# Two residual, layer-normed graph layers: adjacency aggregation, then masked attention

A Trainium2 kernel in raw Bass, and a series of changes to it. Each change is traced through the code, then its result is given.

The kernel first forms h = item · w_item + b_item in SBUF, then walks blocks of 512 rows: VectorE turns adjacency tiles, TensorE contracts them with h and adds x · w_user, ScalarE applies the ReLU, and the residual, layer norm and attention scores follow. Edge masks, normalised rows and scores go to DRAM scratch, and a second pass over blocks of 1024 rows computes the masked attention sums in PSUM and normalises them into `out`. Each engine runs its own program, and hand-placed semaphores order every hand-over between engines and DMA queues. The eight PSUM banks carry several names each (`h_banks`, `ps_setup`, `acc1`, `ps_out` and others), so a bank changes its use from phase to phase. The asserts make `NC` even and a multiple of 5, and `load_t` covers at most 96 steps, so `NC` is 10 and `HALVES` is 20.

## The inputs

The reference program's inputs, by name, type and shape:

~~~text
x: float32 [10000, 128]
adj: float32 [10000, 10000]
L0_gnn_item_feat: float32 [10000, 128]
L0_gnn_W_item: float32 [128, 128]
L0_gnn_b_item: float32 [128]
L0_gnn_W_user: float32 [128, 128]
L0_gnn_b_user: float32 [128]
L1_gnn_W: float32 [128, 128]
L1_gnn_a: float32 [256, 1]
~~~

## The kernel

This version passes the check below. Parts that the changes do not touch are left out, as marked.

~~~python
from contextlib import ExitStack
import concourse.bass as bass
from concourse import mybir
ALU = mybir.AluOpType
ACT = mybir.ActivationFunctionType
F32 = mybir.dt.float32
U8 = mybir.dt.uint8
U32 = mybir.dt.uint32
AX_X = mybir.AxisListType.X
P = 128
D = 128
Q = 32
A = P // Q
IB = 512
TPB = IB // P
SB = 2 * IB
SPC = 8
LN_EPS = 1e-5
SLOPE = 0.2
F_CAP = 75.0
EMPTY = 1e-18
LOWEST = -3.0e38
def resnorm_two_graph_layers(nc, x, adj, item, w_item, b_item, w_user, b_user, w_att, a_att, out):
    N = x.shape[0]
    NB = N // IB
    TAIL = N - NB * IB
    TG = -(-TAIL // Q)
    TW = TG * Q
    STEPS = -(-N // P)
    WIN = STEPS * Q
    BASE = [0, WIN, 2 * WIN, N - WIN]
    DUP = 3 * WIN - BASE[3]
    NC = -(-STEPS // SPC)
    LS = STEPS - (NC - 1) * SPC
    NP = NB * IB + IB
    HC = NC // 2
    RAW = 5
    HG = IB // Q // 2
    PW = 2 * SPC * Q
    UPB = NC
    HALVES = 2 * NC
    NK = (NB + 1) // 2
    KW = IB + TAIL
    TZ = D + 2
    OD = D + 1
    SG = 4
    SGROUPS = -(-STEPS // SG)
    S1 = 64
    SPLIT = STEPS - 2 * SPC
    ITEM_GROUPS = [(0,), (1,), (2,)] + [(c, c + 1) for c in range(3, NC - 1, 2)] + [(NC - 1,)]
    WB = IB // 4
    assert NC % 2 == 0 and NB % 2 == 1 and UPB % RAW == 0 and 0 < DUP < P and TG > HG and NK == NC
    assert TAIL == 2 * P + 16 and S1 % SG == 0 and BASE[3] + S1 * Q <= NB * IB and BASE[3] + Q * Q <= (NB - 2) * IB
    def steps_of(c):
        return SPC if c < NC - 1 else LS
    with ExitStack() as ctx:
        def sb(name, shape, dt=F32):
            return ctx.enter_context(nc.sbuf_tensor(name, shape, dt))
        def sem(name):
            return ctx.enter_context(nc.semaphore(name))
        mask_dram = nc.dram_tensor("mask_scratch", [NB + 1, P, NC * WB], U32, kind="Internal").ap()
        x1_dram = nc.dram_tensor("x1_scratch", [NP, D], F32, kind="Internal").ap()
        t_dram = nc.dram_tensor("t_scratch", [1, NP], F32, kind="Internal").ap()
        s_dram = nc.dram_tensor("s_scratch", [1, NP], F32, kind="Internal").ap()
# ... lines 65 to 124 left out
        stats = sb("stats", [P, 2 * TPB, 6])
        mv = sb("mv", [P, 2 * TPB, 2])
        std_o = sb("std_o", [P, 2 * TPB])
        rstd_o = sb("rstd_o", [P, 2 * TPB])
        mean_r = sb("mean_r", [P, 2 * TPB])
        banks = [ctx.enter_context(nc.psum_tensor(f"bank{i}", [P, IB], F32)) for i in range(8)]
        acc1 = banks[0:2]
        ps_z, ps_tst = banks[3:5], banks[5]
        item_banks = (banks[4:6], banks[2:4])
        h_banks = (banks[0:2], banks[6:8])
        ps_setup = banks[6:8]
        acc2 = (banks[0:2], banks[2:4])
        ps_out = banks[4:7]
        ps_top = banks[7]
# ... lines 139 to 162 left out
        mask_made = sem("mask_made")
        packed_to_4 = sem("packed_to_4")
        packed_to_2 = sem("packed_to_2")
        packed_to_1 = sem("packed_to_1")
        masks_stored = [sem("masks_stored0"), sem("masks_stored1")]
        x_loaded = sem("x_loaded")
        x_turned = sem("x_turned")
        relu_done = sem("relu_done")
        residual_added = sem("residual_added")
        z_rows_ready = sem("z_rows_ready")
        norm1_stats = sem("norm1_stats")
        norm1_moments = sem("norm1_moments")
        norm1_deviations = sem("norm1_deviations")
# ... lines 176 to 231 left out
        def blocks(eng, body):
            body(0, 0, IB, True)
            body(1, 1, IB, False)
            body(2, 0, IB, False)
            with eng.Fori(3, NB - 1, 2) as k:
                body(k, 1, IB, False)
                body(k + 1, 0, IB, False)
            body(NB, 1, TW, False)
        def super_blocks(eng, body):
            body(0, 0, SB, True)
            body(1, 1, SB, False)
            with eng.Fori(1, NK // 2 - 1) as half:
                body(2 * half, 0, SB, False)
                body(2 * half + 1, 1, SB, False)
            body(NK - 2, 0, SB, False)
            body(NK - 1, 1, KW, False)
        def is_first(k):
            return isinstance(k, int) and k == 0
        def tiles_of(width):
            return [(t, min(P, width - t * P)) for t in range(-(-width // P))]
        PARTS = [(0, IB // P), (IB // P, len(tiles_of(KW)))]
        def last_rows(n):
            return min(P, KW - n * P)
        def last_sums_at(t):
            return (ps_out[t // 2], (t % 2) * OD) if t < PARTS[0][1] else (ps_out[2], (t - PARTS[1][0]) * OD)
        def prob_of(k, b):
            late = isinstance(k, int) and k == NK - 1 and b >= SPLIT + SPC
            return prob_late[:, b - SPLIT - SPC, :] if late else prob[:, b % SPC, :]
        def load_adjacency(eng, k, u, width, quarters):
            pair, half, slot = u // 2, u % 2, u % RAW
            cols = PW if pair < HC - 1 else (SPC + LS) * Q
            if u >= RAW:
                v = u - RAW
                eng.wait_ge(half_turned, k * HALVES + 4 * (v // 2) + v % 2 + 3)
            elif not is_first(k):
                v = u + UPB - RAW
                eng.wait_ge(half_turned, (k - 1) * HALVES + 4 * (v // 2) + v % 2 + 3)
            for a in quarters:
                lo = BASE[a] + pair * PW
                if half == 0 or width == IB:
                    src = adj[bass.ds(k * IB + half * HG * Q, HG * Q), lo:lo + cols].rearrange("(g i) w -> i g w", i=Q)
                    dst = raw[a * Q:(a + 1) * Q, slot, :, 0:cols]
                else:
                    rows = TAIL - HG * Q
                    src = adj[N - rows:N, lo:lo + cols]
                    dst = raw[a * Q:a * Q + rows, slot, 0, 0:cols]
                eng.dma_start(dst, src).then_inc(adj_loaded[slot], 16)
        def load_items(eng, group, quarters):
            chunks = ITEM_GROUPS[group]
            n = steps_of(chunks[0])
            for a in quarters:
                lo = BASE[a] + chunks[0] * SPC * Q
                rows = item[lo:lo + len(chunks) * n * Q, :]
                home = h[a * Q:(a + 1) * Q, chunks[0] * SPC:chunks[0] * SPC + len(chunks) * n, :]
                if n == SPC:
                    rows = rows.rearrange("(c j s) d -> j c (s d)", c=len(chunks), j=Q)
                    home = home.rearrange("p (c s) d -> p c (s d)", c=len(chunks))
                else:
                    rows = rows.rearrange("(s j) d -> j s d", j=Q)
                eng.dma_start(home, rows).then_inc(item_loaded[group], 16)
        @block.sync
        def _(sp):
            sp.dma_start(w_in[:, 0, :], w_item).then_inc(w_item_loaded, 16)
            load_items(sp, 0, (0, 1))
            sp.dma_start(vectors[:, 0:D], b_item.rearrange("(a d) -> a d", a=1)).then_inc(vectors_loaded, 16)
            sp.dma_start(vectors[:, D:3 * D], a_att.rearrange("d a -> a d")).then_inc(vectors_loaded, 16)
            sp.dma_start(vectors[:, 3 * D:4 * D], b_user.rearrange("(a d) -> a d", a=1)).then_inc(vectors_loaded, 16)
            for group in range(1, len(ITEM_GROUPS)):
                load_items(sp, group, (0, 1))
            for u in range(RAW):
                load_adjacency(sp, 0, u, IB, (0, 1))
            for n, w in ((1, w_user), (2, w_att)):
                sp.dma_start(w_in[:, n, :], w).then_inc(weights_loaded, 16)
            sp.dma_start(x_in.rearrange("p (t d) -> p t d", d=D), x[0:IB, :].rearrange("(t p) d -> p t d", p=P)).then_inc(x_loaded, 16)
            def load_x(k, width):
                sp.wait_ge(x_turned, k)
                blocks_in = x_in.rearrange("p (b f) -> p b f", f=Q)
                for a in range(A):
                    cols = slice(a * Q, (a + 1) * Q)
                    if width == IB:
                        src = x[bass.ds(k * IB, IB), cols].rearrange("(b i) f -> i b f", i=Q)
                        sp.dma_start(blocks_in[a * Q:(a + 1) * Q, :, :], src).then_inc(x_loaded, 16)
                    else:
                        full = TAIL // Q
                        src = x[NB * IB:NB * IB + full * Q, cols].rearrange("(b i) f -> i b f", i=Q)
                        sp.dma_start(blocks_in[a * Q:(a + 1) * Q, 0:full, :], src).then_inc(x_loaded, 16)
                        rest = TAIL - full * Q
                        sp.dma_start(blocks_in[a * Q:a * Q + rest, full, :], x[N - rest:N, cols]).then_inc(x_loaded, 16)
            def block_loads(k, par, width, first):
                for u in range(UPB):
                    if first and u < RAW:
                        continue
                    if u == 0:
                        load_x(k, width)
                    load_adjacency(sp, k, u, width, (0, 1))
            blocks(sp, block_loads)
            def load_mask(k, par):
                for half in range(2):
                    src = mask_dram[bass.ds(2 * k + half, 1), :, :].rearrange("o p (c w) -> (o p) c w", w=WB)
                    sp.dma_start(packed_in[:, par, :, half * WB:(half + 1) * WB], src).then_inc(mask_loaded[par], 16)
            def load_x1(k):
                if not is_first(k):
                    sp.wait_ge(residual2_added, k)
                sp.dma_start(x1_in.rearrange("p (t d) -> p t d", d=D),
                             x1_dram[bass.ds(k * SB, SB), :].rearrange("(t p) d -> p t d", p=P)).then_inc(x1_loaded, 16)
            def load_t(part):
                for lo in ((0,) if part == 0 else (Q, 2 * Q)):
                    n = min(STEPS, lo + Q) - lo
                    for a in range(A):
                        src = t_dram[:, BASE[a] + lo * Q:BASE[a] + (lo + n) * Q].rearrange("o (s j) -> (o s) j", j=Q)
                        sp.dma_start(t_blocks[a * Q:a * Q + n, lo:lo + Q], src).then_inc(t_loaded[part], 16)
            def load_right(part):
                lo, hi = ((0, S1 // 2), (S1 // 2, S1), (S1, STEPS))[part]
                for a in range(A):
                    rows = x1_dram[BASE[a] + lo * Q:BASE[a] + hi * Q, :]
                    sp.dma_start(awh[a * Q:(a + 1) * Q, lo:hi, :], rows.rearrange("(s j) d -> j s d", j=Q)).then_inc(awh_loaded[part], 16)
            last = NB * HALVES
            sp.wait_ge(h_ready, NC)
            for half in range(2):
                sp.wait_ge(masks_stored[half], 16 * 4)
# ... lines 352 to 355 left out
            sp.wait_ge(x1_stored_dram, 16 * NB)
            sp.wait_ge(half_turned, last + 2 * 6)
            load_right(0)
            sp.wait_ge(half_turned, last + 2 * 8)
            load_right(1)
            sp.wait_ge(chunk_contracted, NC * (NB + 1))
# ... lines 362 to 365 left out
            load_right(2)
            sp.wait_ge(half_turned, last + HALVES)
            sp.wait_ge(s_stored_dram, 16 * (NB + 1))
            sp.dma_start(f_row[:, SB:NP], s_dram[:, SB:NP].to_broadcast([P, NP - SB])).then_inc(s_loaded[1], 16)
            for half in range(2):
                sp.wait_ge(masks_stored[half], 16 * (NB + 1))
            def layer2(k, par, width, first):
                if not (isinstance(k, int) and k >= NK - 1):
                    if not (isinstance(k, int) and k >= NK - 2):
                        sp.wait_ge(mask_unpacked, (k + 1) * NC)
                        load_mask(k + 2, par)
                    load_x1(k + 1)
# ... lines 378 to 383 left out
            sp.wait_ge(last_rows_dve, 3)
            sp.dma_start(out[lo + IB + 2 * P:N, :], o_out[0:TAIL - 2 * P, IB // P + 2, :]).then_inc(rows_stored, 16)
        @block.gpsimd
        def _(pool):
            nc.gpsimd.memset(ones[:, :], 1.0).then_inc(constants_made, 1)
            nc.gpsimd.memset(ident, 0.0).then_inc(constants_made, 1)
            pool.wait_ge(constants_made, 2)
            nc.gpsimd.affine_select(out=ident, in_=ident, compare_op=ALU.not_equal, fill=1.0, base=0,
                                    pattern=[[-1, P]], channel_multiplier=1).then_inc(constants_made, 1)
            for n in range(SPC):
                bit = 1 << (SPC - 1 - n)
                nc.gpsimd.memset(bit_of.bitcast(U8)[:, 4 * n:4 * n + 4], bit)
                last = nc.gpsimd.memset(bit_inv[:, n:STEPS:SPC], 1.0 / bit)
            last.then_inc(constants_made, 1)
            nc.gpsimd.memset(eps_col[:, :], LN_EPS)
            nc.gpsimd.memset(x1_acc[:, :], 0.0)
            nc.gpsimd.memset(t_blocks[:, :], 0.0)
            nc.gpsimd.memset(t_max[:, :], LOWEST).then_inc(constants_made, 1)
            pool.wait_ge(constants_made, 4)
            nc.gpsimd.affine_select(out=drop_last[:, :], in_=ident, compare_op=ALU.not_equal, fill=-1.0, base=1 - P,
                                    pattern=[[0, P]], channel_multiplier=1).then_inc(constants_made, 1)
            pool.wait_ge(constants_made, 6)
            nc.gpsimd.affine_select(out=drop_last[:, :], in_=drop_last[:, :], compare_op=ALU.not_equal, fill=0.0, base=2 - 2 * P,
                                    pattern=[[1, P]], channel_multiplier=1).then_inc(constants_made, 1)
            whole = DUP // Q
            pool.wait_ge(constants_made, 7)
            nc.gpsimd.memset(bit_inv[3 * Q:P, 0:whole], 0.0).then_inc(constants_made, 1)
            pool.wait_ge(constants_made, 8)
            nc.gpsimd.memset(bit_inv[3 * Q:3 * Q + DUP % Q, whole:whole + 1], 0.0).then_inc(constants_made, 1)
            pool.wait_ge(constants_made, 9)
            pool.wait_ge(h_ready, 1)
            nc.gpsimd.memset(h[3 * Q:P, 0:whole, :], 0.0).then_inc(h_cleared, 1)
            pool.wait_ge(h_cleared, 1)
            nc.gpsimd.memset(h[3 * Q:3 * Q + DUP % Q, whole:whole + 1, :], 0.0).then_inc(h_cleared, 1)
        @block.tensor
        def _(pe):
            def item_transposes(c):
                for group, chunks in enumerate(ITEM_GROUPS):
                    if c == chunks[0]:
                        pe.wait_ge(item_loaded[group], 16 * A)
                if c >= 2:
                    pe.wait_ge(item_turned_sb, c - 1)
                order = ident.rearrange("p (a g j) -> p g a j", a=A, j=Q // SPC) if steps_of(c) == SPC else ident
                for s in range(steps_of(c)):
                    to = item_banks[c % 2][s // 4][:, (s % 4) * P:(s % 4 + 1) * P]
                    mm = nc.tensor.transpose(to, h[:, c * SPC + s, :], order)
                mm.then_inc(item_turned, 1)
            def h_products(c):
                n = steps_of(c)
                pe.wait_ge(item_turned_sb, c + 1)
                if c >= 2:
                    pe.wait_ge(h_ready, c - 1)
                for s in range(n):
                    mm = nc.tensor.matmul(h_banks[c % 2][s // 4][:, (s % 4) * D:(s % 4 + 1) * D],
                                          item_t[:, c % 2, s * P:(s + 1) * P], w_t[:, 0, :], start=True, stop=True)
                mm.then_inc(h_product, 1)
            def keep_busy(bank, n):
                for _ in range(n):
                    nc.tensor.matmul(bank[:, 0:P], ones[:, :], ones[:, :], start=True, stop=True)
            pe.wait_ge(constants_made, 1)
            keep_busy(banks[1], 13)
            pe.wait_ge(constants_made, 3)
            pe.wait_ge(w_item_loaded, 16)
            nc.tensor.transpose(ps_setup[0][:, 0:D], w_in[:, 0, :], ident).then_inc(w_item_turned, 1)
            item_transposes(0)
            item_transposes(1)
            pe.wait_ge(vectors_loaded, 48)
            nc.tensor.matmul(ps_setup[1][:, 0:D], ones[0:1, :], vectors[0:1, 0:D], start=True, stop=True)
            for n, lo in enumerate((2 * D, D, 3 * D)):
                mm = nc.tensor.matmul(ps_setup[1][:, D + n:D + n + 1], vectors[0:1, lo:lo + D], ones[0:1, 0:1], start=True, stop=True)
            mm.then_inc(vectors_spread, 1)
            pe.wait_ge(w_item_turned_sb, 1)
            for c in range(NC):
                if 1 <= c < NC - 1:
                    item_transposes(c + 1)
                if c == 1:
                    pe.wait_ge(vectors_sb, 1)
                h_products(c)
            def weight_products(c):
                if c == 4:
                    pe.wait_ge(weights_loaded, 16 * 2)
                    for n in (1, 2):
                        mm = nc.tensor.transpose(banks[3 + n][:, 0:D], w_in[:, n, :], ident)
                    mm.then_inc(weights_turned, 1)
                if c == 5:
                    pe.wait_ge(x_loaded, 16)
                    for t in range(TPB):
                        mm = nc.tensor.transpose(banks[2][:, t * P:(t + 1) * P], x_in[:, t * D:(t + 1) * D], ident)
                    mm.then_inc(first_x_turned, 1)
                if c == 6:
                    pe.wait_ge(weights_turned_sb, 1)
                    nc.tensor.matmul(banks[3][:, 0:2], w_t[:, 2, :], a_cols[:, :], start=True, stop=True).then_inc(wa_product, 1)
                if c == 7:
                    pe.wait_ge(wa_sb, 1)
                    nc.tensor.matmul(ps_setup[0][:, 0:2], ones[:, :], w_ts[:, :], start=True, stop=True)
                    pe.wait_ge(constants_made, 7)
                    nc.tensor.matmul(ps_setup[1][:, 0:D], drop_last[:, :], w_in[:, 2, :], start=True, stop=True).then_inc(setup_products, 1)
            def z_rows(k, width):
                pe.wait_ge(residual_added, k + 1)
                if is_first(k):
                    pe.wait_ge(z_right_made, 1)
                else:
                    pe.wait_ge(x1_rows_ready, k)
                for t, m in tiles_of(width):
                    mm = nc.tensor.matmul(ps_z[t // 2][0:m, (t % 2) * TZ:(t % 2 + 1) * TZ], yz[:, t * P:t * P + m], z_right[:, :],
                                          start=True, stop=True)
                mm.then_inc(z_rows_ready, 1)
            def scores_back(k):
                pe.wait_ge(scores_made, k + 1)
                if not is_first(k):
                    pe.wait_ge(scores_sb, k)
                nc.tensor.transpose(ps_tst[0:2 * TPB, 0:P], ts_col[:, :, :].rearrange("p o t -> p (o t)"), ident).then_inc(scores_turned, 1)
            def contract(k, par, width, first):
                live = width if width == IB else TAIL
                for c in range(NC):
                    if first:
                        pe.wait_ge(h_ready, c + 1)
                        if c == 0:
                            pe.wait_ge(h_cleared, 2)
                    pe.wait_ge(half_turned, k * HALVES + 2 * c + 2)
                    if c == 0 and not (isinstance(k, int) and k < 2):
                        pe.wait_ge(relu_done, k - 1)
                    if c == (8 if first else 4):
                        pe.wait_ge(x_turned, k + 1)
                        if first:
                            pe.wait_ge(weights_turned_sb, 1)
                        nc.tensor.matmul(acc1[par][:, 0:live], w_t[:, 1, :], x_t[:, 0:live], start=False, stop=False)
                    for s in range(steps_of(c)):
                        mm = nc.tensor.matmul(acc1[par][:, 0:live], h[:, c * SPC + s, :],
                                              adj_t[:, c % 2, s * width:s * width + live],
                                              start=(c == 0 and s == 0), stop=(c == NC - 1 and s == LS - 1))
                    mm.then_inc(chunk_contracted, 1)
                    if first:
                        weight_products(c)
                    else:
                        if c == 2:
                            z_rows(k - 1, IB)
                        if c == 7:
                            scores_back(k - 1)
            blocks(pe, contract)
            z_rows(NB, TAIL)
            pe.wait_ge(top_partial, 1)
            nc.tensor.transpose(ps_top[0:1, 0:P], t_part[:, :], ident).then_inc(top_turned, 1)
            pe.wait_ge(top_found, 1)
            nc.tensor.matmul(ps_top[:, P:P + 1], ones[0:1, :], t_top[0:1, 0:1], start=True, stop=True).then_inc(top_broadcast, 1)
            scores_back(NB)
            def out_products(k, width):
                pe.wait_ge(sums_sb, 2 * (k + 1))
                if not is_first(k):
                    pe.wait_ge(exp_done, k)
                for t, m in tiles_of(width):
                    mm = nc.tensor.matmul(ps_out[t // 3][0:m, (t % 3) * OD:(t % 3 + 1) * OD], sums[:, t * P:t * P + m], w_fin[:, :],
                                          start=True, stop=True)
                mm.then_inc(out_product, 1)
            def layer2(k, par, width, first):
                if not (isinstance(k, int) and k < 2):
                    pe.wait_ge(sums_sb, 2 * (k - 1))
                for b in range(STEPS):
# ... lines 542 to 554 left out
                    if first and b == 40:
                        pe.wait_ge(x1_summed, NB + 1)
                        for t in range(TPB):
                            mm = nc.tensor.matmul(ps_top[:, 0:1], x1_acc[:, t * P:(t + 1) * P], ones[:, 0:1],
                                                  start=t == 0, stop=t == TPB - 1)
                        mm.then_inc(x1_sum_product, 1)
            super_blocks(pe, layer2)
            def last_products(part):
                pe.wait_ge(sums_sb, 2 * (NK - 1) + part + 1)
                for t in range(*PARTS[part]):
                    bank, at = last_sums_at(t)
                    mm = nc.tensor.matmul(bank[:, at:at + OD], sums[:, t * P:(t + 1) * P], w_fin[:, :], start=True, stop=True)
                mm.then_inc(last_product, 1)
            for b in range(SPLIT, STEPS):
                right = nc.tensor.matmul(acc2[1][1][:, 0:TAIL], awh[:, b, :], prob_of(NK - 1, b)[:, IB:KW], start=False, stop=b == STEPS - 1)
# ... lines 570 to 575 left out
        def _(dve):
            dve.wait_ge(w_item_turned, 1)
            nc.vector.tensor_copy(w_t[:, 0, :], ps_setup[0][:, 0:D]).then_inc(w_item_turned_sb, 1)
            dve.wait_ge(vectors_spread, 1)
            nc.vector.tensor_copy(a_cols[:, :], ps_setup[1][:, D:D + 2])
# ... lines 581 to 583 left out
            def half_transposed(k, c, half, width):
                u = 2 * (c // 2) + half
                steps = steps_of(c)
                groups = HG if half == 0 or width == IB else TG - HG
                if c % 2 == 0:
                    dve.wait_ge(adj_loaded[u % RAW], (k * (UPB // RAW) + u // RAW + 1) * (16 * A))
                if half == 0 and not (is_first(k) and c < 2):
                    dve.wait_ge(chunk_contracted, k * NC + c - 1)
                    dve.wait_ge(mask_made, k * NC + c - 1)
                dst = adj_t[:, c % 2, 0:steps * width].rearrange("p (s g i) -> p s g i", s=steps, i=Q)[:, :, half * HG:half * HG + groups, :]
                src = raw[:, u % RAW, 0:groups, (c % 2) * SPC * Q:((c % 2) * SPC + steps) * Q].rearrange("p g (s i) -> p s g i", i=Q)
                nc.vector.transpose(dst, src).then_inc(half_turned, 1)
            def residual(k, width):
                dve.wait_ge(relu_done, k + 1)
                nc.vector.tensor_tensor(yz[:, 0:width], yz[:, 0:width], x_t[:, 0:width], ALU.add).then_inc(residual_added, 1)
            def x_transposed(k, width):
                if is_first(k):
                    dve.wait_ge(first_x_turned, 1)
                    nc.vector.tensor_copy(x_t, banks[2][:, :]).then_inc(x_turned, 1)
                    return
                dve.wait_ge(x_loaded, (1 if width == IB else 5) * 16 + 64 * k)
                dve.wait_ge(residual_added, k)
                nc.vector.transpose(x_t[:, 0:width], x_in[:, 0:width]).then_inc(x_turned, 1)
            def z_of(t):
                return ps_z[t // 2], (t % 2) * TZ
            def row_stats1(k, width):
                dve.wait_ge(z_rows_ready, k + 1)
                tiles = tiles_of(width)
                for t, m in tiles:
                    bank, at = z_of(t)
                    last = nc.vector.bn_stats(stats[0:m, t, :], bank[0:m, at:at + D])
                last.then_inc(norm1_stats, 1)
                dve.wait_ge(norm1_stats, k + 1)
                nc.vector.nop(nofuse=True)
                for t, m in tiles:
                    last = nc.vector.bn_aggr(mv[0:m, t, :], stats[0:m, t, :])
                last.then_inc(norm1_moments, 1)
            def scores(k, width):
                nt = len(tiles_of(width))
# ... lines 623 to 627 left out
                for q in range(-(-nt // 2)):
                    m = min(2, nt - 2 * q)
                    last = nc.vector.tensor_tensor(ts_col[:, :, 2 * q:2 * q + m].rearrange("p o t -> p t o"),
                                                   ps_z[q][:, 0:m * TZ].rearrange("p (t d) -> p t d", d=TZ)[:, :, D:TZ],
                                                   rstd_o[:, 2 * q:2 * q + m, None].to_broadcast([P, m, 2]), ALU.mult)
                last.then_inc(scores_made, 1)
                dve.wait_ge(scores_made, k + 1)
                if width == IB:
                    nc.vector.reduce_max(t_max[:, bass.ds(k, 1)], ts_col[:, 0, :], AX_X).then_inc(t_max_taken, 1)
                else:
                    nc.vector.reduce_max(t_max[:, NB:NB + 1], ts_col[:, 0, 0:2], AX_X)
                    nc.vector.tensor_copy(t_max[0:TAIL - 2 * P, NB + 1:NB + 2], ts_col[0:TAIL - 2 * P, 0, 2:3]).then_inc(t_max_taken, 1)
            def normed(k, width):
                if not is_first(k):
                    dve.wait_ge(x1_stored_dram, 16 * k)
                    dve.wait_ge(x1_summed, k)
                for t, m in tiles_of(width):
                    bank, at = z_of(t)
                    last = nc.vector.tensor_scalar(x1_rows[0:m, t, :], bank[0:m, at:at + D], mv[0:m, t, 0:1],
                                                   rstd_o[0:m, t:t + 1], ALU.subtract, ALU.mult)
                last.then_inc(x1_rows_ready, 1)
            def summed(k, width):
                dve.wait_ge(x1_rows_ready, k + 1)
                if width == IB:
                    nc.vector.tensor_tensor(x1_acc[:, :], x1_acc[:, :], x1_rows.rearrange("p t d -> p (t d)"), ALU.add).then_inc(x1_summed, 1)
                else:
                    dve.wait_ge(x1_summed, k)
                    nc.vector.tensor_tensor(x1_acc[:, 0:2 * D], x1_acc[:, 0:2 * D], x1_rows[:, 0:2, :].rearrange("p t d -> p (t d)"), ALU.add)
                    live = TAIL - 2 * P
                    nc.vector.tensor_tensor(x1_acc[0:live, 2 * D:3 * D], x1_acc[0:live, 2 * D:3 * D], x1_rows[0:live, 2, :], ALU.add).then_inc(x1_summed, 1)
            packs = packing[:, :].rearrange("p (s w) -> p s w", w=WB)
            def pack1(k, c, width):
                dve.wait_ge(mask_made, k * NC + c + 1)
                w = width // 4
                m = mask_out[:, c % 2, 0:SPC * width].bitcast(U32).rearrange("p (s w) -> p s w", s=SPC)
                nc.vector.scalar_tensor_tensor(out=packs[:, 0:4, 0:w], in0=m[:, 0:4, :], scalar=4, in1=m[:, 4:8, :],
                                               op0=ALU.logical_shift_left, op1=ALU.bitwise_or).then_inc(packed_to_4, 1)
            def pack2(k, c, width):
                dve.wait_ge(packed_to_4, k * NC + c + 1)
                w = width // 4
                nc.vector.scalar_tensor_tensor(out=packs[:, 4:6, 0:w], in0=packs[:, 0:2, 0:w], scalar=2, in1=packs[:, 2:4, 0:w],
                                               op0=ALU.logical_shift_left, op1=ALU.bitwise_or).then_inc(packed_to_2, 1)
            def pack3(k, c, width):
                dve.wait_ge(packed_to_2, k * NC + c + 1)
                if c % HC == 0 and not is_first(k):
                    dve.wait_ge(masks_stored[c // HC], 16 * k)
                w = width // 4
                at = (c % HC) * WB
                nc.vector.scalar_tensor_tensor(out=packed[:, c // HC, at:at + w], in0=packs[:, 4, 0:w], scalar=1,
                                               in1=packs[:, 5, 0:w], op0=ALU.logical_shift_left, op1=ALU.bitwise_or).then_inc(packed_to_1, 1)
            for c in range(NC):
                if c == NC - 3:
                    half_transposed(0, 0, 0, IB)
                if c == NC - 1:
                    half_transposed(0, 0, 1, IB)
                n = steps_of(c)
                dve.wait_ge(h_product, c + 1)
                for q in range(-(-n // 4)):
                    m = min(4, n - 4 * q)
                    last = nc.vector.tensor_tensor(h[:, c * SPC + 4 * q:c * SPC + 4 * q + m, :],
                                                   h_banks[c % 2][q][:, 0:m * D].rearrange("p (s d) -> p s d", d=D),
                                                   b_item_row[:, None, :].to_broadcast([P, m, D]), ALU.add)
                last.then_inc(h_ready, 1)
            def transposes(k, par, width, first):
                for c in range(NC):
# ... lines 693 to 701 left out
                        pack3(*two)
                    if not first or c >= 1:
                        pack1(*one)
                    if first and c == 5:
                        dve.wait_ge(weights_turned, 1)
                        for n in (1, 2):
                            last = nc.vector.tensor_copy(w_t[:, n, :], banks[3 + n][:, 0:D])
                        last.then_inc(weights_turned_sb, 1)
                    if first and c == 7:
                        dve.wait_ge(wa_product, 1)
                        nc.vector.tensor_copy(w_ts[:, :], banks[3][:, 0:2]).then_inc(wa_sb, 1)
                    if first and c == 9:
                        dve.wait_ge(setup_products, 1)
                        nc.vector.scalar_tensor_tensor(out=z_right[:, D:TZ], in0=ps_setup[0][:, 0:2], scalar=-1.0 / D, in1=w_ts[:, :],
                                                       op0=ALU.mult, op1=ALU.add)
                        nc.vector.tensor_copy(w_fin[:, 0:D], ps_setup[1][:, 0:D])
                        nc.vector.tensor_copy(w_fin[:, D:OD], ident[:, P - 1:P]).then_inc(z_right_made, 1)
                    if not first and c == 2:
                        residual(k - 1, IB)
                    if c == (6 if first else 2):
                        x_transposed(k, width)
                    if not first:
                        if c == 4:
                            row_stats1(k - 1, IB)
                        if c == 5:
                            scores(k - 1, IB)
# ... lines 728 to 730 left out
            blocks(dve, transposes)
            def unpack(k, par, width, c, steps=None):
                w = width // 4
                lo, hi = steps or (0, steps_of(c))
# ... lines 735 to 758 left out
            nc.vector.tensor_scalar(shift[:, 0:1], top, -1.0, None, ALU.mult)
            nc.vector.tensor_scalar(shift[:, 1:2], top, 1.0 - SLOPE, None, ALU.mult).then_inc(shifts_made, 1)
            def capped(k):
                dve.wait_ge(s_loaded[0 if is_first(k) else 1], 16)
                mine = f_row[:, 0:SB] if is_first(k) else f_row[:, bass.ds(k * SB, SB)]
                nc.vector.tensor_scalar(mine, mine, shift[:, 2:3], None, ALU.min).then_inc(s_capped, 1)
            def ab_columns(part):
                lo, hi = (0, Q) if part == 0 else (Q, STEPS)
                dve.wait_ge(columns_made, part + 1)
                nc.vector.tensor_tensor(ab_col[:, lo:hi], a_col[:, lo:hi], bit_inv[:, lo:hi], ALU.mult).then_inc(ab_made, 1)
# ... lines 769 to 773 left out
            def empty_rows():
                dve.wait_ge(x1_sum_product, 1)
                nc.vector.tensor_scalar(not_last[:, :], ident[:, P - 1:P], -1.0, 1.0, ALU.mult, ALU.add).then_inc(empty_steps, 1)
                dve.wait_ge(empty_steps, 1)
                nc.vector.scalar_tensor_tensor(out=empty_part[:, :], in0=ps_top[:, 0:1], scalar=EMPTY / N, in1=not_last[:, :],
                                               op0=ALU.mult, op1=ALU.mult).then_inc(empty_steps, 1)
                dve.wait_ge(empty_steps, 2)
                nc.vector.scalar_tensor_tensor(out=empty_sums[:, :], in0=ident[:, P - 1:P], scalar=EMPTY, in1=empty_part[:, :],
                                               op0=ALU.mult, op1=ALU.add).then_inc(empty_made, 1)
            def denominators(bank, n):
                return bank[:, 0:n * OD].rearrange("p (t d) -> p t d", d=OD)[:, :, D:OD]
            def reciprocals_of(k, width):
                nt = len(tiles_of(width))
                dve.wait_ge(out_product, k + 1)
                for q in range(-(-nt // 3)):
                    m = min(3, nt - 3 * q)
                    last = nc.vector.reciprocal(den_inv[:, 3 * q:3 * q + m, None], denominators(ps_out[q], m))
                last.then_inc(reciprocals, 1)
# ... lines 792 to 810 left out
            def scales2(k, width):
                nt = len(tiles_of(width))
                dve.wait_ge(norm2_deviations, k + 1)
                nc.vector.reciprocal(rstd_o[:, 0:nt], std_o[:, 0:nt]).then_inc(norm2_steps, 1)
                dve.wait_ge(norm2_steps, 2 * k + 1)
                nc.vector.scalar_tensor_tensor(out=mean_r[:, 0:nt], in0=mv[:, 0:nt, 0:1].rearrange("p t o -> p (t o)"), scalar=-1.0,
                                               in1=rstd_o[:, 0:nt], op0=ALU.mult, op1=ALU.mult).then_inc(norm2_steps, 1)
# ... lines 818 to 920 left out
        def _(act):
# ... lines 922 to 926 left out
            for c in range(NC):
# ... lines 928 to 934 left out
                for q in range(-(-n // 4)):
                    m = min(4, n - 4 * q)
                    last = nc.scalar.copy(turned[:, 4 * q:4 * q + m, :], item_banks[c % 2][q][:, 0:m * P].rearrange("p (s q) -> p s q", s=m))
                last.then_inc(item_turned_sb, 1)
            for u in range(3, RAW):
                load_adjacency(act, 0, u, IB, (2, 3))
            def mask_chunk(k, c, width):
                act.wait_ge(half_turned, k * HALVES + 2 * c + 2)
                if not (is_first(k) and c < 2):
                    act.wait_ge(packed_to_4, k * NC + c - 1)
                w = steps_of(c) * width
                nc.scalar.activation(mask_out[:, c % 2, 0:w], adj_t[:, c % 2, 0:w], ACT.Sign).then_inc(mask_made, 1)
            def store_masks(k, half):
                act.wait_ge(packed_to_1, k * NC + (half + 1) * HC)
                act.dma_start(mask_dram[bass.ds(k, 1), :, half * HC * WB:(half + 1) * HC * WB].rearrange("o p w -> (o p) w"),
                              packed[:, half, :]).then_inc(masks_stored[half], 16)
            def loads_ahead(k, c, nxt):
                for u in (c + RAW - 1, c + RAW):
                    if u < UPB:
                        load_adjacency(act, k, u, IB if nxt else TW, (2, 3))
                    elif nxt:
                        load_adjacency(act, k + 1, u - UPB, nxt, (2, 3))
            def relu(k, par, width):
                act.wait_ge(chunk_contracted, NC * (k + 1))
                if not is_first(k):
                    act.wait_ge(z_rows_ready, k)
                nc.scalar.activation(yz[:, 0:width], acc1[par][:, 0:width], ACT.Relu, bias=b_user_col[:, 0:1]).then_inc(relu_done, 1)
            def deviations(k, width):
                nt = len(tiles_of(width))
                act.wait_ge(norm1_moments, k + 1)
                if not is_first(k):
                    act.wait_ge(norm1_reciprocals, k)
                nc.scalar.activation(std_o[:, 0:nt], mv[:, 0:nt, 1:2].rearrange("p t o -> p (t o)"), ACT.Sqrt,
                                     bias=eps_col[:, 0:1]).then_inc(norm1_deviations, 1)
            def x1_stored(k):
                act.wait_ge(x1_rows_ready, k + 1)
                act.dma_start(x1_dram[bass.ds(k * IB, IB), :].rearrange("(t p) d -> p t d", p=P), x1_rows).then_inc(x1_stored_dram, 16)
            def scores_out(k):
                act.wait_ge(scores_turned, k + 1)
                if not is_first(k):
                    act.wait_ge(t_stored_dram, 16 * k)
                    act.wait_ge(s_stored_dram, 16 * k)
                nc.scalar.copy(ts_row[:, :], ps_tst[0:2 * TPB, 0:P]).then_inc(scores_sb, 1)
                act.wait_ge(scores_sb, k + 1)
                act.dma_start(t_dram[:, bass.ds(k * IB, IB)].rearrange("o (t p) -> (o t) p", p=P), ts_row[0:TPB, :]).then_inc(t_stored_dram, 16)
                act.dma_start(s_dram[:, bass.ds(k * IB, IB)].rearrange("o (t p) -> (o t) p", p=P), ts_row[TPB:2 * TPB, :]).then_inc(s_stored_dram, 16)
            def layer1(k, par, width, first, nxt=IB):
                for c in range(NC):
                    if c % 2 == 1:
# ... lines 984 to 1014 left out
            def columns(part):
                lo, hi = (0, Q) if part == 0 else (Q, STEPS)
                act.wait_ge(t_cols_made, part + 1)
                t = t_cols[:, lo:hi]
                nc.scalar.activation(a_col[:, lo:hi], t, ACT.Exp, bias=shift[:, 0:1])
                nc.scalar.activation(c_col[:, lo:hi], t, ACT.Exp, bias=shift[:, 1:2], scale=-(1.0 - SLOPE)).then_inc(columns_made, 1)
            def f_part(k):
                act.wait_ge(s_capped, k + 1)
                mine = f_row[:, 0:SB] if is_first(k) else f_row[:, bass.ds(k * SB, SB)]
                nc.scalar.activation(mine, mine, ACT.Exp, bias=shift[:, 1:2], scale=1.0 - SLOPE).then_inc(f_ready, 1)
            def right_factors(lo, hi):
                for g in range(lo // SG, -(-hi // SG)):
                    n = min(hi, (g + 1) * SG)
                    for b in range(g * SG, n):
                        nc.scalar.activation(awh[:, b, 0:D - 1], awh[:, b, 0:D - 1], ACT.Copy, scale=ab_col[:, b:b + 1])
                    nc.scalar.copy(awh[:, g * SG:n, D - 1:D], ab_col[:, g * SG:n, None]).then_inc(right_ready, 1)
# ... lines 1031 to 1117 left out
_INS = ['x', 'adj', 'L0_gnn_item_feat', 'L0_gnn_W_item', 'L0_gnn_b_item', 'L0_gnn_W_user', 'L0_gnn_b_user', 'L1_gnn_W', 'L1_gnn_a']
def kernel(**inputs):
# ... lines 1120 to 1125 left out
    for name in _INS:
        a = _np.ascontiguousarray(inputs[name])
        arrays[f"in_{name}_dram"] = a
        args.append(nc.dram_tensor(f"in_{name}_dram", a.shape, _mybir.dt.from_np(a.dtype), kind="ExternalInput").ap())
    out = nc.dram_tensor("out_0_dram", inputs['x'].shape, _mybir.dt.float32, kind="ExternalOutput").ap()
# ... lines 1131 to 1134 left out
~~~

## The check

Each version is built for the chip and then run in the instruction-level simulator with its race detector on. The run must end, and the outputs must be finite and agree with the reference within bounds. A version can fail by a data race (a PSUM bank conflict among them), a semaphore race, a deadlock, NaN or inf, wrong values, a read of memory that it has not written, or a refusal by the build. The simulator fills memory that was never written with NaN and refuses most reads of bytes that still belong to an earlier tile.

## Change 1, to the kernel above

~~~diff
--- before.py
+++ after.py
@@ -441,7 +441,11 @@
                 for _ in range(n):
                     nc.tensor.matmul(bank[:, 0:P], ones[:, :], ones[:, :], start=True, stop=True)
             pe.wait_ge(constants_made, 1)
-            keep_busy(banks[1], 13)
+            for a in range(A):
+                rows = slice(a * Q, (a + 1) * Q)
+                nc.tensor.matmul((banks[0], banks[1], banks[3], banks[6])[a][:, 0:2 * P], ones[rows, :],
+                                 ones[rows, None, :].to_broadcast([Q, 2, P]), start=True, stop=True, tile_position=(a * Q, 0))
+            keep_busy(banks[1], 6)
             pe.wait_ge(constants_made, 3)
             pe.wait_ge(w_item_loaded, 16)
             nc.tensor.transpose(ps_setup[0][:, 0:D], w_in[:, 0, :], ident).then_inc(w_item_turned, 1)
~~~

The change replaces the thirteen warm-up matmuls into `banks[1]` with four matmuls, each on one 32-row strip of `ones` and into its own bank, followed by six of the old ones. Two things are to be checked: whether matmuls from different row tiles never write one bank at the same time, and whether every later reader of `banks[0]`, `banks[1]`, `banks[3]` and `banks[6]` sees only data rewritten since.

The four new matmuls take partitions 0–31, 32–63, 64–95 and 96–127 of `ones`, and `(banks[0], banks[1], banks[3], banks[6])[a]` gives each its own bank, 2 × 128 = 256 of 512 columns. The PSUM page of the Trainium skill forbids different row tiles of one tiling mode in one bank at the same time. `keep_busy(banks[1], 6)`, the `w_item` transpose and the item and h products contract over all 128 partitions, so they are not another strip. The one-row products go to `ps_setup[1]`, which is `banks[7]`. No two row tiles share a bank.

In `banks[6]` the `w_item` transpose rewrites columns 0:128 before `w_item_turned` lets VectorE copy exactly those, and `h_products(1)` later rewrites all 512. `h_products(0)` fills `banks[0]` and `banks[1]` with eight `start=True` products of 128 columns before `h_product`. `item_transposes(1)` fills `banks[3]` with steps 4 to 7 before `item_turned`. Matmuls start and complete in program order, so each of these increments follows the overwriting, and no reader meets a warm-up value.

Verdict: it passes the check.

Result: the version passed the check.

## Change 2, on top of change 1

~~~diff
--- before.py
+++ after.py
@@ -300,9 +300,8 @@
                 load_items(sp, group, (0, 1))
             for u in range(RAW):
                 load_adjacency(sp, 0, u, IB, (0, 1))
-            for n, w in ((1, w_user), (2, w_att)):
-                sp.dma_start(w_in[:, n, :], w).then_inc(weights_loaded, 16)
-            sp.dma_start(x_in.rearrange("p (t d) -> p t d", d=D), x[0:IB, :].rearrange("(t p) d -> p t d", p=P)).then_inc(x_loaded, 16)
+            sp.dma_start(w_in[:, 1, :], w_user).then_inc(weights_loaded, 16)
+            sp.dma_start(x_in, x[0:IB, :].rearrange("(p t) d -> p (t d)", t=TPB)).then_inc(x_loaded, 16)
             def load_x(k, width):
                 sp.wait_ge(x_turned, k)
                 blocks_in = x_in.rearrange("p (b f) -> p b f", f=Q)
@@ -531,6 +530,7 @@
             pe.wait_ge(top_found, 1)
             nc.tensor.matmul(ps_top[:, P:P + 1], ones[0:1, :], t_top[0:1, 0:1], start=True, stop=True).then_inc(top_broadcast, 1)
             scores_back(NB)
+            keep_busy(ps_out[2], 15)
             def out_products(k, width):
                 pe.wait_ge(sums_sb, 2 * (k + 1))
                 if not is_first(k):
@@ -603,7 +603,8 @@
             def x_transposed(k, width):
                 if is_first(k):
                     dve.wait_ge(first_x_turned, 1)
-                    nc.vector.tensor_copy(x_t, banks[2][:, :]).then_inc(x_turned, 1)
+                    nc.vector.tensor_copy(x_t.rearrange("p (i t) -> p i t", t=TPB),
+                                      banks[2][:, :].rearrange("p (t i) -> p i t", t=TPB)).then_inc(x_turned, 1)
                     return
                 dve.wait_ge(x_loaded, (1 if width == IB else 5) * 16 + 64 * k)
                 dve.wait_ge(residual_added, k)
@@ -942,6 +943,7 @@
                 last.then_inc(item_turned_sb, 1)
             for u in range(3, RAW):
                 load_adjacency(act, 0, u, IB, (2, 3))
+            act.dma_start(w_in[:, 2, :], w_att).then_inc(weights_loaded, 16)
             def mask_chunk(k, c, width):
                 act.wait_ge(half_turned, k * HALVES + 2 * c + 2)
                 if not (is_first(k) and c < 2):
~~~

The change loads the first x block with four consecutive rows per partition, reorders its columns in `x_transposed`, moves the `w_att` load to the scalar queue and adds fifteen matmuls into `ps_out[2]`. Two things are to be checked: whether column n of `x_t` ends up holding row n of x, and whether `banks[6]` holds nothing still needed when `keep_busy` writes it.

With `TPB` = 4 the new load puts row 4p + t of x in partition p, columns 128t to 128t + 127. Transpose t writes `banks[2][:, t * P:(t + 1) * P]`, so column 128t + p holds row 4p + t. The copy reads element (i, t) at column 128t + i and writes it at column 4i + t of `x_t`, so column n holds row n. `weights_loaded` gains 16 from the sync queue and 16 from the scalar queue, into different slices of `w_in`, and PE waits for `16 * 2`, which needs both.

`ps_out[2]` is `banks[6]`. Its last earlier product is the `ps_setup[0][:, 0:2]` matmul at `c == 7`, read by VectorE at `c == 9`. VectorE is a strict FIFO and `z_right_made` sits two instructions after that read. PE waits for it in `z_rows(0)`, long before `scores_back(NB)`, so nothing is pending. The warm-up fills columns 0:128, and `out_products` rewrites columns 0:258 with `start=True` tiles 6 and 7 before `out_product` releases a reader.

Verdict: it passes the check.

Result: the version passed the check.

## Change 3, on top of change 2

~~~diff
--- before.py
+++ after.py
@@ -166,6 +166,7 @@
         packed_to_1 = sem("packed_to_1")
         masks_stored = [sem("masks_stored0"), sem("masks_stored1")]
         x_loaded = sem("x_loaded")
+        first_x_loaded = sem("first_x_loaded")
         x_turned = sem("x_turned")
         relu_done = sem("relu_done")
         residual_added = sem("residual_added")
@@ -300,8 +301,6 @@
                 load_items(sp, group, (0, 1))
             for u in range(RAW):
                 load_adjacency(sp, 0, u, IB, (0, 1))
-            sp.dma_start(w_in[:, 1, :], w_user).then_inc(weights_loaded, 16)
-            sp.dma_start(x_in, x[0:IB, :].rearrange("(p t) d -> p (t d)", t=TPB)).then_inc(x_loaded, 16)
             def load_x(k, width):
                 sp.wait_ge(x_turned, k)
                 blocks_in = x_in.rearrange("p (b f) -> p b f", f=Q)
@@ -414,6 +413,10 @@
             nc.gpsimd.memset(h[3 * Q:P, 0:whole, :], 0.0).then_inc(h_cleared, 1)
             pool.wait_ge(h_cleared, 1)
             nc.gpsimd.memset(h[3 * Q:3 * Q + DUP % Q, whole:whole + 1, :], 0.0).then_inc(h_cleared, 1)
+            pool.wait_ge(h_ready, 6)
+            pool.dma_start(w_in[:, 1, :], w_user).then_inc(weights_loaded, 16)
+            pool.dma_start(w_in[:, 2, :], w_att).then_inc(weights_loaded, 16)
+            pool.dma_start(x_in, x[0:IB, :].rearrange("(p t) d -> p (t d)", t=TPB)).then_inc(first_x_loaded, 16)
         @block.tensor
         def _(pe):
             def item_transposes(c):
@@ -469,7 +472,7 @@
                         mm = nc.tensor.transpose(banks[3 + n][:, 0:D], w_in[:, n, :], ident)
                     mm.then_inc(weights_turned, 1)
                 if c == 5:
-                    pe.wait_ge(x_loaded, 16)
+                    pe.wait_ge(first_x_loaded, 16)
                     for t in range(TPB):
                         mm = nc.tensor.transpose(banks[2][:, t * P:(t + 1) * P], x_in[:, t * D:(t + 1) * D], ident)
                     mm.then_inc(first_x_turned, 1)
@@ -524,7 +527,9 @@
                         if c == 7:
                             scores_back(k - 1)
             blocks(pe, contract)
+            keep_busy(ps_out[2], 4)
             z_rows(NB, TAIL)
+            keep_busy(ps_out[2], 10)
             pe.wait_ge(top_partial, 1)
             nc.tensor.transpose(ps_top[0:1, 0:P], t_part[:, :], ident).then_inc(top_turned, 1)
             pe.wait_ge(top_found, 1)
@@ -606,7 +611,7 @@
                     nc.vector.tensor_copy(x_t.rearrange("p (i t) -> p i t", t=TPB),
                                       banks[2][:, :].rearrange("p (t i) -> p i t", t=TPB)).then_inc(x_turned, 1)
                     return
-                dve.wait_ge(x_loaded, (1 if width == IB else 5) * 16 + 64 * k)
+                dve.wait_ge(x_loaded, (0 if width == IB else 64) + 64 * k)
                 dve.wait_ge(residual_added, k)
                 nc.vector.transpose(x_t[:, 0:width], x_in[:, 0:width]).then_inc(x_turned, 1)
             def z_of(t):
@@ -943,7 +948,6 @@
                 last.then_inc(item_turned_sb, 1)
             for u in range(3, RAW):
                 load_adjacency(act, 0, u, IB, (2, 3))
-            act.dma_start(w_in[:, 2, :], w_att).then_inc(weights_loaded, 16)
             def mask_chunk(k, c, width):
                 act.wait_ge(half_turned, k * HALVES + 2 * c + 2)
                 if not (is_first(k) and c < 2):
~~~

The change moves the `w_user`, `w_att` and first x loads to the GPSIMD queue, counts that x load on `first_x_loaded`, and adds `keep_busy` matmuls around `z_rows(NB, TAIL)`. Two things are to be checked: whether each new `x_loaded` threshold equals the total reached once that block has fully landed, and whether the wait for `h_ready` at 6 can always be met before PE needs `weights_loaded`.

`load_x` issues four DMAs of 16 for a full block, 64 in all, and eight for the tail, 128. With the first block counted on `first_x_loaded`, `x_loaded` stands at 64k once block k has landed, and at 64(`NB` − 1) + 128 = 64`NB` + 64 for the tail. `(0 if width == IB else 64) + 64 * k` equals both. The next `load_x` waits for `x_turned`, which the transpose of the present block raises, so no later DMA can fill the count early.

`h_ready` rises once per chunk, to 10. Its sixth increment follows `h_product` 6, and PE issues `h_products(5)` before `blocks(pe, contract)`, while `weights_loaded` is first awaited in `weight_products(4)` inside `contract`. Pool's two `h_cleared` memsets precede its wait, so nothing hangs on Pool meanwhile. The two weight loads then give 32.

The added `keep_busy` calls write `banks[6]`, whose last earlier VectorE reader, at `c == 9`, precedes the `z_right_made` that PE awaited in `z_rows(0)`. `out_products` later overwrites them.

Verdict: it passes the check.

Result: the version passed the check.

## Change 4, on top of change 2

~~~diff
--- before.py
+++ after.py
@@ -524,13 +524,14 @@
                         if c == 7:
                             scores_back(k - 1)
             blocks(pe, contract)
+            keep_busy(ps_out[2], 4)
             z_rows(NB, TAIL)
+            keep_busy(ps_out[2], 10)
             pe.wait_ge(top_partial, 1)
             nc.tensor.transpose(ps_top[0:1, 0:P], t_part[:, :], ident).then_inc(top_turned, 1)
             pe.wait_ge(top_found, 1)
             nc.tensor.matmul(ps_top[:, P:P + 1], ones[0:1, :], t_top[0:1, 0:1], start=True, stop=True).then_inc(top_broadcast, 1)
             scores_back(NB)
-            keep_busy(ps_out[2], 15)
             def out_products(k, width):
                 pe.wait_ge(sums_sb, 2 * (k + 1))
                 if not is_first(k):
~~~

The change removes the fifteen `keep_busy` matmuls after `scores_back(NB)` and places four before `z_rows(NB, TAIL)` and ten after it, all into `ps_out[2]`. Two things are to be checked: whether every vector-engine read of the earlier contents of `banks[6]` is ordered before these matmuls, and whether each later product in `ps_out[2]` overwrites what they leave.

`banks[6]` carries three earlier contents that VectorE reads. The `w_item` transpose is read before `w_item_turned_sb`, for which PE waits ahead of the h loop. The h products of odd chunks are read by the additions that raise `h_ready`, and `contract(0)` waits for `c + 1` of them up to 10. The `ps_setup[0][:, 0:2]` product of `c == 7` is read by VectorE's `scalar_tensor_tensor` at `c == 9`. `z_right_made` follows two instructions later on the same strict FIFO, and PE waits for it in `z_rows(0)`, called from `contract(1)`. The first `keep_busy(ps_out[2], 4)` stands after every `contract`, so all three reads are over. `z_rows(NB, TAIL)` itself uses banks 3 and 4.

The 4 + 10 matmuls leave values in columns 0:128. `out_products` puts tiles 6 and 7 of a 1024-row block at columns 0:129 and 129:258, and `last_products` puts tiles 4 to 6 at 0, 129 and 258. All have `start=True`, so each replaces the data, and `out_product` or `last_product` is raised only by the final one. No reader sees the filler.

Verdict: it passes the check.

Result: the version passed the check.

## Change 5, on top of change 2

~~~diff
--- before.py
+++ after.py
@@ -442,7 +442,7 @@
             pe.wait_ge(constants_made, 1)
             for a in range(A):
                 rows = slice(a * Q, (a + 1) * Q)
-                nc.tensor.matmul((banks[0], banks[1], banks[3], banks[6])[a][:, 0:2 * P], ones[rows, :],
+                nc.tensor.matmul((banks[0], banks[1], banks[6], banks[7])[a][:, 0:2 * P], ones[rows, :],
                                  ones[rows, None, :].to_broadcast([Q, 2, P]), start=True, stop=True, tile_position=(a * Q, 0))
             keep_busy(banks[1], 6)
             pe.wait_ge(constants_made, 3)
@@ -524,7 +524,9 @@
                         if c == 7:
                             scores_back(k - 1)
             blocks(pe, contract)
+            keep_busy(ps_out[2], 4)
             z_rows(NB, TAIL)
+            keep_busy(ps_out[2], 10)
             pe.wait_ge(top_partial, 1)
             nc.tensor.transpose(ps_top[0:1, 0:P], t_part[:, :], ident).then_inc(top_turned, 1)
             pe.wait_ge(top_found, 1)
~~~

The change sends the last two row-strip warm-up matmuls to `banks[6]` and `banks[7]` and adds fourteen `keep_busy` matmuls into `ps_out[2]` around `z_rows(NB, TAIL)`. Two things are to be checked: whether the setup and h products overwrite the warm-up values in `banks[6]` and `banks[7]` before any read, and whether every earlier reader of `banks[6]` has finished when the added `keep_busy` calls write it.

In `banks[6]` the `w_item` transpose rewrites columns 0:128, the only ones copied, and `h_products(1)` rewrites all 512. In `banks[7]` the setup products rewrite columns 0:131, among them the `D:D + 2` that `a_cols` takes. The warm-up values are not read. The added `keep_busy` calls follow the `z_right_made` wait of `z_rows(0)`, raised after VectorE's last earlier read of `banks[6]`, so that place holds too.

The strip with a = 3 writes `banks[7]` from rows 96–127 of the array, in 32-row mode. The first setup product, `ones[0:1, :]` with `vectors[0:1, 0:D]`, sits at partition 0, so it runs in row tile 0 of that mode and writes the same bank, columns 0:128. Different row tiles of one tiling mode run concurrently, and software must order their writes to one bank and quadrant. The waits between, `constants_made`, `w_item_loaded`, `item_loaded` and `vectors_loaded`, come from Pool and DMA; none reports the strip finished. The two writes are unordered. On a chip, six full-array matmuls and seventeen transposes, started and completed in program order, would separate them; the check still demands an ordering.

Verdict: it fails with a data race.

Result: the version failed with a data race.

~~~text
PsumBankConflict: PSUM bank conflict (core 0): PE WRITE(bank7) and the earlier PE WRITE(bank7) both use PSUM bank 7, partitions 0-31, and nothing orders them: the earlier instruction is PE instruction #4 and engine PE is only synchronized with PE instructions through #0. PSUM collision: two Tensor Engine matmuls from different row tiles (stationary operands at SBUF partitions 96 and 0, tiling mode 32x128) write the same PSUM bank quadrant (partitions 0-127 and 0-127) without ordering. The PE array runs different row tiles of one tiling mode concurrently; on trn2 this is NRT error 1004 (PSUM_COLLISION) at 4 or more fp32 columns per matmul and silently wrong sums at 1-2 columns. Order the two with a semaphore wait, or put them on different banks. (neuron-cc's scheduler fences such pairs, in a pass concourse does not run; Tile serializes the accesses to each PSUM bank.)
[cut]
~~~

## Change 6, to the kernel above

~~~diff
--- before.py
+++ after.py
@@ -166,6 +166,7 @@
         packed_to_1 = sem("packed_to_1")
         masks_stored = [sem("masks_stored0"), sem("masks_stored1")]
         x_loaded = sem("x_loaded")
+        first_x_loaded = sem("first_x_loaded")
         x_turned = sem("x_turned")
         relu_done = sem("relu_done")
         residual_added = sem("residual_added")
@@ -527,6 +528,7 @@
             pe.wait_ge(top_found, 1)
             nc.tensor.matmul(ps_top[:, P:P + 1], ones[0:1, :], t_top[0:1, 0:1], start=True, stop=True).then_inc(top_broadcast, 1)
             scores_back(NB)
+            keep_busy(ps_out[2], 15)
             def out_products(k, width):
                 pe.wait_ge(sums_sb, 2 * (k + 1))
                 if not is_first(k):
~~~

The change declares a semaphore `first_x_loaded`, which nothing increments or waits on, and adds fifteen `keep_busy` matmuls into `ps_out[2]` after `scores_back(NB)`. Two things are to be checked: whether the kernel's semaphores, with `first_x_loaded` added, fit the number available, and whether `banks[6]` has no pending reader and no live sums when the matmuls write it.

The printed lines wait on or increment 70 single semaphores and seven lists: five for `adj_loaded`, seven for `item_loaded`, three for `awh_loaded` and two each for `masks_stored`, `mask_loaded`, `t_loaded` and `s_loaded`. That makes 93, and `first_x_loaded` is one more. The overview page of the Trainium skill gives 256 per NeuronCore, of which some are reserved, which likely leaves enough for any that the printed lines do not use; the two gaps beside the printed declarations are 80 lines, and most of the 93 are already declared there. With no wait and no increment the new name orders nothing.

`ps_out[2]` is `banks[6]`. The `ps_setup[0][:, 0:2]` product at `c == 7` is read by VectorE at `c == 9`, ahead of `z_right_made` on a strict FIFO, and `z_rows(0)` waits for that. The matmuls stand after `scores_back(NB)`, so no reader is pending. The first `out_products` comes later in PE's program, so no sums are live. Its `start=True` tiles 6 and 7 cover columns 0:258 and replace the filler in 0:128 before `out_product` is raised.

Verdict: it passes the check.

Result: the version passed the check.

## Change 7, on top of change 1

~~~diff
--- before.py
+++ after.py
@@ -166,6 +166,7 @@
         packed_to_1 = sem("packed_to_1")
         masks_stored = [sem("masks_stored0"), sem("masks_stored1")]
         x_loaded = sem("x_loaded")
+        first_x_loaded = sem("first_x_loaded")
         x_turned = sem("x_turned")
         relu_done = sem("relu_done")
         residual_added = sem("residual_added")
@@ -415,6 +416,10 @@
             nc.gpsimd.memset(h[3 * Q:P, 0:whole, :], 0.0).then_inc(h_cleared, 1)
             pool.wait_ge(h_cleared, 1)
             nc.gpsimd.memset(h[3 * Q:3 * Q + DUP % Q, whole:whole + 1, :], 0.0).then_inc(h_cleared, 1)
+            pool.wait_ge(h_ready, 6)
+            pool.dma_start(w_in[:, 1, :], w_user).then_inc(weights_loaded, 16)
+            pool.dma_start(w_in[:, 2, :], w_att).then_inc(weights_loaded, 16)
+            pool.dma_start(x_in, x[0:IB, :].rearrange("(p t) d -> p (t d)", t=TPB)).then_inc(first_x_loaded, 16)
         @block.tensor
         def _(pe):
             def item_transposes(c):
@@ -470,7 +475,7 @@
                         mm = nc.tensor.transpose(banks[3 + n][:, 0:D], w_in[:, n, :], ident)
                     mm.then_inc(weights_turned, 1)
                 if c == 5:
-                    pe.wait_ge(x_loaded, 16)
+                    pe.wait_ge(first_x_loaded, 16)
                     for t in range(TPB):
                         mm = nc.tensor.transpose(banks[2][:, t * P:(t + 1) * P], x_in[:, t * D:(t + 1) * D], ident)
                     mm.then_inc(first_x_turned, 1)
@@ -525,12 +530,15 @@
                         if c == 7:
                             scores_back(k - 1)
             blocks(pe, contract)
+            keep_busy(ps_out[2], 4)
             z_rows(NB, TAIL)
+            keep_busy(ps_out[2], 10)
             pe.wait_ge(top_partial, 1)
             nc.tensor.transpose(ps_top[0:1, 0:P], t_part[:, :], ident).then_inc(top_turned, 1)
             pe.wait_ge(top_found, 1)
             nc.tensor.matmul(ps_top[:, P:P + 1], ones[0:1, :], t_top[0:1, 0:1], start=True, stop=True).then_inc(top_broadcast, 1)
             scores_back(NB)
+            keep_busy(ps_out[2], 15)
             def out_products(k, width):
                 pe.wait_ge(sums_sb, 2 * (k + 1))
                 if not is_first(k):
@@ -603,9 +611,10 @@
             def x_transposed(k, width):
                 if is_first(k):
                     dve.wait_ge(first_x_turned, 1)
-                    nc.vector.tensor_copy(x_t, banks[2][:, :]).then_inc(x_turned, 1)
+                    nc.vector.tensor_copy(x_t.rearrange("p (i t) -> p i t", t=TPB),
+                                      banks[2][:, :].rearrange("p (t i) -> p i t", t=TPB)).then_inc(x_turned, 1)
                     return
-                dve.wait_ge(x_loaded, (1 if width == IB else 5) * 16 + 64 * k)
+                dve.wait_ge(x_loaded, (0 if width == IB else 64) + 64 * k)
                 dve.wait_ge(residual_added, k)
                 nc.vector.transpose(x_t[:, 0:width], x_in[:, 0:width]).then_inc(x_turned, 1)
             def z_of(t):
~~~

The change adds GPSIMD loads of `w_user`, `w_att` and the first x block, waits on `first_x_loaded`, reorders `x_t`, lowers the `x_loaded` thresholds and adds `keep_busy` matmuls. Two things are to be checked: whether all writes of `x_in` and `w_in` are ordered against each other and their readers, and whether `weights_loaded` at 32 and the new `x_loaded` values imply that the needed data has landed.

The version it starts from has `for n, w in ((1, w_user), (2, w_att)):` and the x load on the sync queue, and the diff removes neither. Pool now writes `w_in[:, 1, :]`, `w_in[:, 2, :]` and `x_in` again after `pool.wait_ge(h_ready, 6)`. The sixth `h_ready` follows `h_product` 6, and PE's waits up to there, such as `w_item_loaded`, `item_loaded`, `vectors_loaded` and `item_turned_sb`, do not include `weights_loaded` or `x_loaded`. Only a waited completion semaphore orders DMAs across queues, so the sync write of `w_in[:, 1, :]` and Pool's are unordered: a data race. It is met first because `w_user` is the first of Pool's three loads.

The counts fail as well. `weights_loaded` totals 64, so 32 can be two copies of `w_user` without `w_att`. `x_loaded` still gains 16 from the sync x load, so a wait for 64k can pass one quarter short. The two x loads use different row layouts, and the reordering copy fits only Pool's. The racing `w_user` bytes are equal, but these faults could give wrong values on a chip.

Verdict: it fails with a data race.

Result: the version failed with a data race.

~~~text
RaceCondition: Single-core race (core 0)
WRITE(w_in) without proper synchronization with prior op WRITE(w_in) that updates weights_loaded to 16, but this WRITE only waited on weights_loaded >= 0. Both are SDMA packets (numbered per (queue, engine) ring, over the whole run, in the order their producers registered them): prior is packets on HWDGE queue of SP (qSPDynamicHW) engines 0,1,2,3,4,5,6,7,8,9,10,11,12,13,14,15 (#28 on engine 0); current is packets on SWDGE queue 0 (qPoolDynamic) engines 0,1,2,3,4,5,6,7,8,9,10,11,12,13,14,15 (#0 on engine 0): different DMA queues, and nothing but a waited semaphore orders packets across queues.  [cut]
[cut]
~~~
